# A change to a kernel

A Trainium2 kernel in raw Bass. Each change is traced through the code before it is run; then its result is given, and at the end why.

## The inputs

From the reference program:

~~~python
kernel_name = 'mk_lm_tower_d1_tok_ids1024_r4_0fcf2e'
~~~

The reference program's inputs, by name, type and shape:

~~~text
x: int32 [8, 512]
L0_tok_emb: float32 [8000, 256]
L0_attn_Wk: float32 [256, 1024]
L0_attn_Wv: float32 [256, 1024]
L0_attn_Wo: float32 [1024, 256]
L0_attn_gate: float32 [16, 2]
L0_attn_freqs: float32 [16, 64]
L0_ffn_w1: float32 [1024, 256]
L0_ffn_conv_w: float32 [1024, 1, 3]
L0_ffn_conv_b: float32 [1024]
L0_ffn_w2: float32 [256, 1024]
~~~

## The kernel

This version passes the check below. Parts that the changes do not touch are left out, as marked.

~~~python
from contextlib import ExitStack
import numpy as np
import concourse.bass as bass
from concourse import mybir
F32 = mybir.dt.float32
F16 = mybir.dt.float16
I32 = mybir.dt.int32
U32 = mybir.dt.uint32
ALU = mybir.AluOpType
ACT = mybir.ActivationFunctionType
AX = mybir.AxisListType
P = 128
SEQS, T, D, C = 8, 512, 256, 1024
VOCAB = 8000
TT = T // P
CT = C // P
DT = D // P
ROWS = SEQS * TT
GROUPS = 4
GC = CT // GROUPS
ROUND = 1.5 * 2.0**23
UNIT = 64.0
ROUND_UNIT = ROUND * UNIT
TURN = 2.0 * np.pi
PHASE = 10.0
KEY_SCALE = float(np.float32(PHASE * UNIT / TURN))
SIN_SCALE = float(np.nextafter(np.float32(TURN / UNIT), np.float32(0)))
TURN_HI = np.floor(TURN * 2**12) / 2**12
TURN_LO = float(np.float32(TURN - TURN_HI))
INV_TURN = float(np.float32(1 / TURN))
PI_DOWN = float(np.nextafter(np.float32(np.pi), np.float32(0)))
HALF_PI = float(np.float32(np.pi / 2))
Q16 = 1536.0
LN_EPS = 1e-5
QUANT_EPS = 1e-5
KEYS = 3
def key_buffer(j):
    return j % KEYS
def key_before(j):
    return max(i for i in range(j - CT, j) if i % CT % KEYS == j % KEYS)
UP = {3: (0, 1, 2), 4: (3, 4, 5), 5: (6, 7, None)}
def up_tiles(j, ffn):
    return UP.get(j, (None,) * 3) if ffn else (None,) * 3
def upto(b, j, per=CT):
    return b * per + (j + 1)
def wait_for(eng, sem, count):
    if isinstance(count, int) and count <= 0:
        return
    eng.wait_ge(sem, count)
def build(nc, tokens, emb, w_key, w_value, w_out, small, w_up, w_down, shape_consts, out):
    with ExitStack() as ctx:
        def sb(name, shape, dt=F32):
            return ctx.enter_context(nc.sbuf_tensor(name, shape, dt))
        def ps(name, shape, dt=F32):
            return ctx.enter_context(nc.psum_tensor(name, shape, dt))
        def sem(name):
            return ctx.enter_context(nc.semaphore(name))
# ... lines 58 to 66 left out
        taps = sb("taps", [P, CT * 3])
# ... lines 68 to 70 left out
        up_w = sb("up_w", [P, DT, C], F16)
# ... lines 72 to 89 left out
        norm2 = sb("norm2", [P, TT, 2])
        rstd2 = sb("rstd2", [P, 2, TT])
        offset2 = sb("offset2", [P, 2, TT])
        aggregate_go = sb("aggregate_go", [P, 1])
        h2 = sb("h2", [P, TT, D])
        x_norm = sb("x_norm", [P, TT, D])
        x_parts = sb("x_parts", [P, 2, DT, T], F16)
        xq_parts = sb("xq_parts", [P, 2, DT, T], F16)
# ... lines 98 to 101 left out
        rot = [sb(f"rot{i}", [P, 4, T]) for i in range(2)]
        att = [sb(f"att{i}", [P, T]) for i in range(2)]
        hid = sb("hid", [P, CT, T])
        hid_q = [sb(f"hid_q{i}", [P, C], F16) for i in range(2)]
        hid_qt = [sb(f"hid_qt{i}", [P, CT, P], F16) for i in range(2)]
        sqrt_diags = sb("sqrt_diags", [P, TT, P])
        amax = sb("amax", [P, TT])
        x_unscale = sb("x_unscale", [P, TT])
        x_scale = sb("x_scale", [P, TT])
        hmax = sb("hmax", [P, TT])
        h_unscale = sb("h_unscale", [P, TT])
# ... lines 113 to 116 left out
        w_scale = sb("w_scale", [P, 2])
        key_stage = prod[0][:, :, :].rearrange("p a t -> p (a t)")
        value_stage = prod[1][:, :, :].rearrange("p a t -> p (a t)")
        mem_flat = [m[:, :, :].rearrange("p a t -> p (a t)") for m in mem]
        up_stage = mem_flat[0][:, 0:DT * C]
        down_stage = mem_flat[1][:, 0:CT * D]
        pos_row = h2[:, 0:2, :].rearrange("p a d -> p (a d)")
        ones = att[0][:, 0:P]
        angles = [rotor[:, g * GC:(g + 1) * GC, 0, :] for g in range(GROUPS)]
        turns = [hid[:, g * GC:(g + 1) * GC, :] for g in range(GROUPS)]
        uv_ps = ps("uv_ps", [P, 2 * T])
        u_ps, v_ps = uv_ps[:, 0:T], uv_ps[:, T:2 * T]
        o_ps = ps("o_ps", [P, TT, D])
        turn_ps = ps("turn_ps", [P, 2 * T])
        hp = [ps(f"hp{i}", [P, T]) for i in range(2)]
        turned_hid = [turn_ps[:, :], uv_ps[:, :]]
        qt_ps = [hp[0][:, :].bitcast(F16), o_ps[:, 0:2, :].rearrange("p a d -> p (a d)").bitcast(F16)]
        down_ps = [hp[1][:, 0:D], o_ps[:, 2, :]]
        def buffer(p, i, buffers):
            return buffers[i % 2 if isinstance(p, int) and p == SEQS - 1 else 0]
        idx_in, key_in, value_in, out_w_in = sem("idx_in"), sem("key_in"), sem("value_in"), sem("out_w_in")
        up_in, down_in, small_in = sem("up_in"), sem("down_in"), sem("small_in")
        encoded = [sem("encoded_first"), sem("encoded_second"), sem("encoded_others")]
        gathered = [sem("gathered_first"), sem("gathered_second"), sem("gathered_others")]
        consts_set, idents_cleared, idents_set = sem("consts_set"), sem("idents_cleared"), sem("idents_set")
        pos_set, pos_ready, angle_ready, turns_rounded, turns_ready = (
            sem("pos_set"), sem("pos_ready"), sem("angle_ready"), sem("turns_rounded"), sem("turns_ready"))
        angle_step, rotor_abs, rotor_ready = sem("angle_step"), sem("rotor_abs"), sem("rotor_ready")
        key_hi, value_hi, weights_split = sem("key_hi"), sem("value_hi"), sem("weights_split")
        abs_summed, abs_total, w_step, ternary, colsum_ready, colsum_set = (
            sem("abs_summed"), sem("abs_total"), sem("w_step"), sem("ternary"), sem("colsum_ready"), sem("colsum_set"))
        zeros_set = sem("zeros_set")
        stats1_ready, norm1_ready, rstd1_step = sem("stats1_ready"), sem("norm1_ready"), sem("rstd1_step")
        x_ready, xt_ready, x_hi, x_rest, x_lo = (
            sem("x_ready"), sem("xt_ready"), sem("x_hi"), sem("x_rest"), sem("x_lo"))
        u_ready, v_ready, round_ready, frac_ready = sem("u_ready"), sem("v_ready"), sem("round_ready"), sem("frac_ready")
        whole_ready = sem("whole_ready")
        abs_ready, trig_ready, prod_ready = sem("abs_ready"), sem("trig_ready"), sem("prod_ready")
        scanned, filled, post_ready, pair_ready, att_ready, out_done = (
            sem("scanned"), sem("filled"), sem("post_ready"), sem("pair_ready"), sem("att_ready"), sem("out_done"))
        roots_set = sem("roots_set")
        h2_ready, stats2_ready, norm2_ready, rstd2_step = (
            sem("h2_ready"), sem("stats2_ready"), sem("norm2_ready"), sem("rstd2_step"))
        x2_ready, quant_step, xq_ready, xqt_ready, xq_hi, xq_rest, xq_lo = (
            sem("x2_ready"), sem("quant_step"), sem("xq_ready"), sem("xqt_ready"), sem("xq_hi"), sem("xq_rest"),
            sem("xq_lo"))
        up_ready, mid_ready, left_ready, conv_ready, hid_ready = (
            sem("up_ready"), sem("mid_ready"), sem("left_ready"), sem("conv_ready"), sem("hid_ready"))
        ht_ready, hscale_step, outscale_ready, hq_ready, qt_ready, qt_copied, down_ready, y_ready = (
            sem("ht_ready"), sem("hscale_step"), sem("outscale_ready"), sem("hq_ready"), sem("qt_ready"),
            sem("qt_copied"), sem("down_ready"), sem("y_ready"))
        out_bank, last_pair, last_turned = sem("out_bank"), sem("last_pair"), sem("last_turned")
        stored = sem("stored")
        def h_tile(b, i, n=1):
            return h[:, bass.ds((b * TT + i) * D, n * D)]
        block = ctx.enter_context(nc.Block())
        @block.sync
        def _(sp):
# ... lines 175 to 189 left out
            def store(b):
                wait_for(sp, y_ready, upto(b, TT - 1, TT))
                sp.dma_start(out[:, bass.ds(b * TT * D, TT * D)], h_tile(b, 0, TT)).then_inc(stored, 16)
            with sp.Fori(0, SEQS) as b:
                store(b)
            sp.wait_ge(stored, 16 * SEQS)
        @block.gpsimd
        def _(pool):
# ... lines 198 to 200 left out
            pool.memset(minus_ident16[:, :], 0.0).then_inc(idents_cleared, 1)
            pool.iota(hid[:, CT - 1, :].bitcast(I32), pattern=[[1, T]], base=0, channel_multiplier=0).then_inc(pos_set, 1)
            def gather(b):
                part = min(b, 2)
                if b <= 2:
                    pool.wait_ge(encoded[part], 16)
                for i in range(b * TT, (b + 1) * TT):
                    pool.indirect_dma_start(
                        out=h[:, i * D:(i + 1) * D], out_offset=None, in_=emb,
                        in_offset=bass.IndirectOffsetOnAxis(ap=idx[:, i:i + 1].bitcast(U32), axis=0),
                        bounds_check=VOCAB - 1, oob_is_err=True, compute_op=ALU.add).then_inc(gathered[part], 16)
            def rsqrt(norm, rstd, step, base):
                shifted, result = rstd[:, 0, :], rstd[:, 1, :]
                pool.tensor_tensor(shifted, norm[:, :, 1], c_eps[:, :], ALU.add).then_inc(step, 1)
                wait_for(pool, step, base + 1)
                pool.tensor_tensor(result, shifted, c_minus_half[:, :], ALU.pow).then_inc(step, 1)
            def scales(norm, rstd, offset, step, base):
                rsqrt(norm, rstd, step, base)
                minus_mean, result = offset[:, 0, :], offset[:, 1, :]
                pool.tensor_tensor(minus_mean, norm[:, :, 0], c_minus_one[:, :], ALU.mult).then_inc(step, 1)
                wait_for(pool, step, base + 3)
                pool.tensor_tensor(result, minus_mean, rstd[:, 1, :], ALU.mult).then_inc(step, 1)
            def norm1_scales(b):
                wait_for(pool, norm1_ready, b + 1)
                wait_for(pool, x_ready, b)
                scales(norm1, rstd1, offset1, rstd1_step, b * 4)
            def norm2_scales(p):
                wait_for(pool, norm2_ready, p + 1)
                scales(norm2, rstd2, offset2, rstd2_step, p * 4)
# ... lines 230 to 239 left out
            def fill(b, j):
                wait_for(pool, scanned, upto(b, j))
                m, q = mem[j % 2], prod[j % 2]
                pool.tensor_tensor(m[:, :, 1:T + 1:2], m[:, :, 0:T:2], q[:, :, 0:T:2], ALU.add).then_inc(filled, 1)
            def add_parts(b, j):
                wait_for(pool, post_ready, upto(b, j))
                r = rot[j % 2]
                pool.tensor_tensor(r[:, 0:2, :], r[:, 0:2, :], r[:, 2:4, :], ALU.add).then_inc(pair_ready, 1)
                wait_for(pool, pair_ready, upto(b, j))
                wait_for(pool, out_done, upto(b, j - 2))
                pool.tensor_tensor(att[j % 2][:, :], r[:, 0, :], r[:, 1, :], ALU.add).then_inc(att_ready, 1)
            def sequence(b, ffn, more):
                for j in range(CT):
                    if ffn and j == 0:
                        add_parts(b - 1, CT - 1)
                    fill(b, j)
                    if ffn and j == 1:
                        norm2_scales(b - 1)
                    if more and j == 1:
                        norm1_scales(b + 1)
                    if j > 0:
                        add_parts(b, j - 1)
# ... lines 262 to 267 left out
        def _(act):
            act.preload_act_table_set("silu_and_others")
            act.wait_ge(pos_set, 1)
            act.activation(pos_row[:, :], hid[:, CT - 1, :].bitcast(I32), ACT.Copy).then_inc(pos_ready, 1)
            act.wait_ge(small_in, 16)
            act.wait_ge(pos_ready, 1)
            for g in range(GROUPS):
# ... lines 275 to 277 left out
                act.wait_ge(angle_ready, g + 1)
                act.activation(turns[g], angles[g], ACT.Copy, scale=INV_TURN, bias=ROUND).then_inc(turns_rounded, 1)
                act.wait_ge(turns_rounded, g + 1)
                act.activation(turns[g], turns[g], ACT.Copy, bias=-ROUND).then_inc(turns_ready, 1)
            act.wait_ge(key_in, 16)
            act.activation(key_w[:, 0, :, :].rearrange("p k c -> p (k c)"), key_stage, ACT.Copy,
                           scale=KEY_SCALE).then_inc(key_hi, 1)
            def turns_again(g):
                act.wait_ge(angle_step, 2 * (g + 1))
                act.activation(turns[g], angles[g], ACT.Copy, scale=INV_TURN, bias=ROUND).then_inc(turns_rounded, 1)
                act.wait_ge(turns_rounded, GROUPS + g + 1)
                act.activation(turns[g], turns[g], ACT.Copy, bias=-ROUND).then_inc(turns_ready, 1)
            act.wait_ge(zeros_set, 1)
            def rotor_trig(g):
                act.wait_ge(angle_step, 2 * GROUPS + 2 * (g + 1))
                act.activation(turns[g], angles[g], ACT.Abs).then_inc(rotor_abs, 1)
                act.activation(rotor[:, g * GC:(g + 1) * GC, 1, :], angles[g], ACT.Sin).then_inc(rotor_abs, 1)
                act.wait_ge(rotor_abs, 2 * g + 2)
                act.activation(angles[g], turns[g], ACT.Sin, bias=half_pi[:, :], scale=-1.0).then_inc(rotor_ready, 1)
            def normalise(b):
                for i in range(TT):
                    x = act.activation(x_norm[:, i, :], h_tile(b, i), ACT.Identity, scale=rstd1[:, 1, i:i + 1],
                                       bias=offset1[:, 1, i:i + 1])
                x.then_inc(x_ready, 1)
            def split_high(b, k):
                wait_for(act, xt_ready, upto(b, k, DT))
                if k == 0:
                    wait_for(act, v_ready, upto(b, -1))
                act.activation(x_parts[:, 0, k, :], uv_ps[:, k * T:(k + 1) * T], ACT.Copy).then_inc(x_hi, 1)
            def split_low(b, k):
                wait_for(act, x_rest, upto(b, k, DT))
                act.activation(x_parts[:, 1, k, :], uv_ps[:, k * T:(k + 1) * T], ACT.Copy).then_inc(x_lo, 1)
            def residual(p):
                final = isinstance(p, int) and p == SEQS - 1
                wait_for(act, scanned, upto(p, CT - 1) if final else upto(p + 1, 0))
                if not final:
                    wait_for(act, out_done, upto(p, CT - 1))
                for i in range(TT):
                    if final and i % 2 == 0:
                        act.wait_ge(out_bank, i // 2 + 1)
                    r = act.activation(h2[:, i, :], o_ps[:, i, :], ACT.Copy, scale=inv_sqrt[:, i:i + 1])
                r.then_inc(h2_ready, 1)
            def normalise2(p):
                wait_for(act, rstd2_step, (p + 1) * 4)
                for i in range(TT):
                    x = act.activation(x_norm[:, i, :], h2[:, i, :], ACT.Identity, scale=rstd2[:, 1, i:i + 1],
                                       bias=offset2[:, 1, i:i + 1])
                x.then_inc(x2_ready, 1)
            def round_x(p):
                wait_for(act, quant_step, p * 4 + 3)
                for i in range(TT):
                    x = act.activation(x_norm[:, i, :], x_norm[:, i, :], ACT.Copy, scale=x_scale[:, i:i + 1], bias=ROUND)
                x.then_inc(quant_step, 1)
            def split_xq_high(p):
                wait_for(act, xqt_ready, p + 1)
                act.activation(xq_parts[:, 0, :, :].rearrange("p k t -> p (k t)"), turn_ps[:, :], ACT.Copy).then_inc(xq_hi, 1)
            def split_xq_low(p):
                wait_for(act, xq_rest, p + 1)
                act.activation(xq_parts[:, 1, :, :].rearrange("p k t -> p (k t)"), turn_ps[:, :], ACT.Copy).then_inc(xq_lo, 1)
            def round_phase(b, j):
                wait_for(act, u_ready, upto(b, j))
                wait_for(act, frac_ready, upto(b, j - 1))
                act.activation(whole[:, :], u_ps[:, :], ACT.Copy, bias=ROUND_UNIT).then_inc(round_ready, 1)
                wait_for(act, round_ready, upto(b, j))
                act.activation(whole[:, :], whole[:, :], ACT.Copy, bias=-ROUND_UNIT).then_inc(whole_ready, 1)
            def trig(b, j):
                k = key[key_buffer(j)]
                wait_for(act, post_ready, upto(b, key_before(j)))
                wait_for(act, frac_ready, upto(b, j))
                act.activation(k[:, 0, 1:T + 1], u_ps[:, :], ACT.Abs).then_inc(abs_ready, 1)
                act.activation(k[:, 1, 1:T + 1], u_ps[:, :], ACT.Sin, scale=SIN_SCALE)
                wait_for(act, abs_ready, upto(b, j))
                act.activation(k[:, 0, 1:T + 1], k[:, 0, 1:T + 1], ACT.Sin, bias=half_pi[:, :],
                               scale=-SIN_SCALE).then_inc(trig_ready, 1)
            def conv_mid(p, i):
                wait_for(act, up_ready, upto(p, i))
                act.activation(hid[:, i, :], hp[i % 2][:, :], ACT.Copy, scale=taps[:, 3 * i + 1:3 * i + 2]).then_inc(mid_ready, 1)
            def silu(p, i):
                wait_for(act, conv_ready, upto(p, i))
                act.activation(hid[:, i, :], hid[:, i, :], ACT.Silu, bias=bias[:, i:i + 1]).then_inc(hid_ready, 1)
            def quantise(p, i):
                wait_for(act, hscale_step, upto(p, i, TT) * 3)
                if i >= 2:
                    wait_for(act, qt_ready, upto(p, i - 2, TT))
                act.activation(hid_q[i % 2][:, :], buffer(p, i, turned_hid), ACT.Copy, bias=Q16,
                               scale=h_scale[:, i:i + 1]).then_inc(hq_ready, 1)
            def copy_qt(p, i):
                wait_for(act, qt_ready, upto(p, i, TT))
                if i >= 2:
                    wait_for(act, down_ready, upto(p, i - 2, TT))
                act.activation(hid_qt[i % 2][:, :, :].rearrange("p c t -> p (c t)"), buffer(p, i, qt_ps),
                               ACT.Copy).then_inc(qt_copied, 1)
            def sequence(b, ffn, more):
                p = b - 1
                for j in range(CT):
# ... lines 373 to 375 left out
                    if ffn and j == 6:
                        copy_qt(p, 0)
                        quantise(p, 1)
                    if more and j == 3:
                        wait_for(act, rstd1_step, (b + 2) * 4)
                    if j < CT - 1:
# ... lines 382 to 384 left out
                        if ffn and j == 2:
                            round_x(p)
                        if before_third is not None:
                            silu(p, before_third)
# ... lines 389 to 438 left out
            act.wait_ge(value_in, 16)
            act.activation(value_w[:, 0, :, :].rearrange("p k c -> p (k c)"), value_stage, ACT.Copy,
                           scale=UNIT).then_inc(value_hi, 1)
            turns_again(2)
            turns_again(3)
            rotor_trig(0)
            round_phase(0, 0)
            trig(0, 0)
            act.wait_ge(out_w_in, 32)
            act.wait_ge(idents_set, 4)
            for i in range(TT):
                d = act.activation(sqrt_diags[:, i, :], ident[:, :], ACT.Copy, scale=unit_sqrt[:, i:i + 1])
            d.then_inc(roots_set, 1)
            act.wait_ge(colsum_ready, 1)
            act.activation(down_colsum[:, :], hp[1][0:1, 0:D], ACT.Copy).then_inc(colsum_set, 1)
            sequence(0, False, True)
            with act.Fori(1, SEQS - 1) as b:
                sequence(b, True, True)
            sequence(SEQS - 1, True, False)
            last = SEQS - 1
            residual(last)
            normalise2(last)
            round_x(last)
            for k in range(DT):
                act.wait_ge(last_turned, k + 1)
                act.activation(xq_parts[:, 0, k, :], turn_ps[:, k * T:(k + 1) * T], ACT.Copy).then_inc(xq_hi, 1)
            for i in range(CT):
                conv_mid(last, i)
                if i:
                    silu(last, i - 1)
            silu(last, CT - 1)
            quantise(last, 0)
            for i in range(1, TT):
                quantise(last, i)
                copy_qt(last, i - 1)
            copy_qt(last, TT - 1)
        @block.tensor
        def _(pe):
            pe.wait_ge(zeros_set, 1)
            pe.wait_ge(abs_summed, 2)
            pe.matmul(hp[0][:, 0:2], ones, abs_sum[:, :], start=True, stop=True).then_inc(abs_total, 1)
            pe.wait_ge(idents_set, 4)
            def turn_half(dest, k):
                for i in range(TT):
                    tr = pe.matmul(dest[:, k * T + i * P:k * T + (i + 1) * P], x_norm[:, i, k * P:(k + 1) * P],
                                   ident[:, :], is_transpose=True, start=i == 0, stop=False, skip_group_check=True)
                return tr
            def take_off(dest, parts, k):
                return pe.matmul(dest[:, k * T:(k + 1) * T], minus_ident16[:, :], parts[:, 0, k, :], start=False,
                                 stop=True, skip_group_check=True)
            def turn_tokens(b, k):
                if k == 0:
                    wait_for(pe, x_ready, b + 1)
                    wait_for(pe, trig_ready, upto(b, -1))
                else:
                    wait_for(pe, prod_ready, upto(b, -1))
                turn_half(uv_ps, k).then_inc(xt_ready, 1)
            def take_off_high(b, k):
                wait_for(pe, x_hi, upto(b, k, DT))
                take_off(uv_ps, x_parts, k).then_inc(x_rest, 1)
            def project(ps_tile, weights, j, signal, more=False):
                n = 0
                for w, x in ((0, 0), (1, 0), (0, 1)):
                    for k in range(DT):
                        mm = pe.matmul(ps_tile[:, :], weights[:, w, k, j * P:(j + 1) * P], x_parts[:, x, k, :],
                                       start=n == 0, stop=n == 3 * DT - 1 and not more,
                                       skip_group_check=more)
                        n += 1
                mm.then_inc(signal, 1)
            def project_key(b, j):
                if j == 0:
                    wait_for(pe, x_lo, upto(b, -1, DT) + DT)
                wait_for(pe, trig_ready, upto(b, j - 1))
                project(u_ps, key_w, j, u_ready, more=True)
            def project_value(b, j):
                wait_for(pe, prod_ready, upto(b, j - 1))
                project(v_ps, value_w, j, v_ready)
            def drop_turns(b, j):
                wait_for(pe, whole_ready, upto(b, j))
                pe.matmul(u_ps[:, :], minus_ident[:, :], whole[:, :], start=False, stop=True,
                          skip_group_check=True).then_inc(frac_ready, 1)
            def weigh_residual(b):
                wait_for(pe, h2_ready, b)
                for i in range(TT):
                    pe.matmul(o_ps[:, i, :], sqrt_diags[:, i, :], h_tile(b, i), start=i % 2 == 0, stop=False,
                              skip_group_check=True)
            def project_out(b, j):
                wait_for(pe, att_ready, upto(b, j))
                for i in range(TT):
                    mm = pe.matmul(o_ps[:, i, :], att[j % 2][:, i * P:(i + 1) * P], out_w[:, j, :],
                                   start=False, stop=j == CT - 1, skip_group_check=True)
                    if isinstance(b, int) and b == SEQS - 1 and j == CT - 1 and i % 2 == 1:
                        mm.then_inc(out_bank, 1)
                if not (isinstance(b, int) and b == SEQS - 1 and j == CT - 1):
                    mm.then_inc(out_done, 1)
            def turn_xq(p):
                wait_for(pe, xq_ready, p + 1)
                turn_half(turn_ps, 0)
                turn_half(turn_ps, 1).then_inc(xqt_ready, 1)
            def take_off_xq(p):
                wait_for(pe, xq_hi, p + 1)
                take_off(turn_ps, xq_parts, 0)
                take_off(turn_ps, xq_parts, 1).then_inc(xq_rest, 1)
            def up(p, i):
                if i == 0:
                    wait_for(pe, xq_lo, p + (DT if isinstance(p, int) and p == SEQS - 1 else 1))
                if i >= 2:
                    wait_for(pe, conv_ready, upto(p, i - 2))
                for x in range(2):
                    for k in range(DT):
                        mm = pe.matmul(hp[i % 2][:, :], up_w[:, k, i * P:(i + 1) * P], xq_parts[:, x, k, :],
                                       start=x == 0 and k == 0, stop=x == 1 and k == DT - 1)
                mm.then_inc(up_ready, 1)
            def turn_hid(p, i):
                two = isinstance(p, int) and p == SEQS - 1
                if i == 0:
                    wait_for(pe, hid_ready, upto(p, CT - 1))
                elif not two:
                    wait_for(pe, hq_ready, upto(p, i - 1, TT))
                elif i >= 2:
                    wait_for(pe, hq_ready, upto(p, i - 2, TT))
                for c in range(CT):
                    tr = pe.transpose(buffer(p, i, turned_hid)[:, c * P:(c + 1) * P], hid[:, c, i * P:(i + 1) * P],
                                      ident[:, :])
                tr.then_inc(ht_ready, 1)
            def turn_q(p, i):
                two = isinstance(p, int) and p == SEQS - 1
                wait_for(pe, hq_ready, upto(p, i, TT))
                if i >= (2 if two else 1):
                    wait_for(pe, qt_copied, upto(p, i - (2 if two else 1), TT))
                for c in range(CT):
                    tr = pe.transpose(buffer(p, i, qt_ps)[:, c * P:(c + 1) * P], hid_q[i % 2][:, c * P:(c + 1) * P],
                                      ident16[:, :])
                tr.then_inc(qt_ready, 1)
            def down(p, i):
                two = isinstance(p, int) and p == SEQS - 1
                wait_for(pe, qt_copied, upto(p, i, TT))
                if i == 0:
                    wait_for(pe, conv_ready, upto(p, CT - 1))
                elif not two or i >= 2:
                    wait_for(pe, y_ready, upto(p, i - (2 if two else 1), TT))
                for c in range(CT):
                    pe.matmul(buffer(p, i, down_ps), hid_qt[i % 2][:, c, :], down_w[:, c, :], start=c == 0, stop=False)
                pe.matmul(buffer(p, i, down_ps), minus_q16[:, :], down_colsum[:, :], start=False,
                          stop=True).then_inc(down_ready, 1)
            def sequence(b, ffn, more):
                p = b - 1
                for j in range(CT):
                    _, second, third = up_tiles(j, ffn)
                    next_first = up_tiles(j + 1, ffn)[0]
                    if ffn and j == 6:
                        turn_hid(p, 1)
                        turn_q(p, 0)
                    if j < CT - 1:
                        project_key(b, j + 1)
                        if second is not None:
                            up(p, second)
                        project_value(b, j + 1)
                        if ffn and j == 6:
                            down(p, 0)
                        drop_turns(b, j + 1)
                        if j == 2:
                            weigh_residual(b)
                        if ffn and j == 2:
                            turn_xq(p)
                            take_off_xq(p)
                    else:
                        if ffn:
                            turn_hid(p, 3)
                        if more:
                            turn_tokens(b + 1, 0)
                        if ffn:
                            turn_q(p, 2)
                        if more:
                            take_off_high(b + 1, 0)
                            turn_tokens(b + 1, 1)
                            take_off_high(b + 1, 1)
                        if ffn:
                            down(p, 2)
                        if more:
                            project_key(b + 1, 0)
                        if ffn:
                            turn_q(p, 3)
                        if more:
                            project_value(b + 1, 0)
                            drop_turns(b + 1, 0)
                        if ffn:
                            down(p, 3)
                    if third is not None:
                        up(p, third)
                    if ffn and j == 6:
                        turn_hid(p, 2)
                        turn_q(p, 1)
                    if ffn and j == 5:
                        turn_hid(p, 0)
                    if j >= 2:
                        project_out(b, j - 2)
                    elif ffn and j == 0:
                        project_out(p, CT - 2)
                        project_out(p, CT - 1)
                    if next_first is not None:
                        up(p, next_first)
                    if ffn and j == 6:
                        down(p, 1)
# ... lines 643 to 651 left out
            for c in range(CT):
                mm = pe.matmul(hp[1][0:1, 0:D], ones16[:, :], down_w[:, c, :], start=c == 0, stop=c == CT - 1)
            mm.then_inc(colsum_ready, 1)
            pe.wait_ge(out_w_in, 32)
            pe.wait_ge(roots_set, 1)
# ... lines 657 to 677 left out
        def _(dve):
# ... lines 679 to 700 left out
            def subtract_turns(g, n, parts):
                dve.wait_ge(turns_ready, n + 1)
                for k, part in enumerate(parts):
                    if k:
                        dve.wait_ge(angle_step, 2 * n + k)
                    dve.scalar_tensor_tensor(angles[g], turns[g], -part, angles[g], ALU.mult, ALU.add).then_inc(angle_step, 1)
            def subtract_again(g):
                subtract_turns(g, GROUPS + g, (TURN,))
                dve.wait_ge(angle_step, 2 * (GROUPS + g) + 1)
                dve.tensor_scalar(angles[g], angles[g], PI_DOWN, -PI_DOWN, ALU.min, ALU.max).then_inc(angle_step, 1)
            def split_weights(w, stage, scale, high):
                dve.wait_ge(high, 1)
                dve.scalar_tensor_tensor(w[:, 1, :, :].rearrange("p k c -> p (k c)"), stage, scale,
                                         w[:, 0, :, :].rearrange("p k c -> p (k c)"), ALU.mult,
                                         ALU.subtract).then_inc(weights_split, 1)
            subtract_turns(0, 0, (TURN_HI, TURN_LO))
            dve.wait_ge(up_in, 16)
            dve.tensor_reduce(abs_sum[:, 0:1], up_stage, AX.X, ALU.add, apply_absolute_value=True).then_inc(abs_summed, 1)
            subtract_turns(1, 1, (TURN_HI, TURN_LO))
            statistics(0)
# ... lines 721 to 724 left out
            dve.wait_ge(down_in, 16)
            dve.tensor_reduce(abs_sum[:, 1:2], down_stage, AX.X, ALU.add, apply_absolute_value=True).then_inc(abs_summed, 1)
            dve.wait_ge(abs_total, 1)
            dve.tensor_scalar(w_mean[:, :], hp[0][:, 0:2], 1.0 / (C * D), QUANT_EPS, ALU.mult, ALU.max).then_inc(w_step, 1)
            dve.wait_ge(w_step, 1)
            dve.reciprocal(w_scale[:, :], w_mean[:, :]).then_inc(w_step, 1)
            dve.tensor_scalar(taps[:, :], taps_in, w_mean[:, 0:1], None, ALU.mult)
            dve.wait_ge(w_step, 2)
            for n, stage in enumerate((up_stage, down_stage)):
                dve.tensor_scalar(stage, stage, w_scale[:, n:n + 1], 1.0, ALU.mult, ALU.min).then_inc(w_step, 1)
            for n, stage in enumerate((up_stage, down_stage)):
                dve.wait_ge(w_step, 3 + n)
                dve.tensor_scalar(stage, stage, -1.0, ROUND, ALU.max, ALU.add).then_inc(w_step, 1)
            subtract_again(1)
            for n, (stage, w) in enumerate(((up_stage, up_w[:, :, :].rearrange("p k c -> p (k c)")),
                                            (down_stage, down_w[:, :, :].rearrange("p c d -> p (c d)")))):
                dve.wait_ge(w_step, 5 + n)
                dve.tensor_scalar(w, stage, ROUND, None, ALU.subtract).then_inc(ternary, 1)
            split_weights(value_w, value_stage, UNIT, value_hi)
            dve.wait_ge(ternary, 2)
# ... lines 745 to 748 left out
            def products(b, j):
                q, k = prod[j % 2], key[key_buffer(j)]
                if isinstance(b, int) and b == 0 and j % GC == 0:
                    dve.wait_ge(rotor_ready, j // GC + 1)
                v = v_ps[:, :].rearrange("p (a t) -> p a t", a=1).broadcast_to([P, 2, T])
                wait_for(dve, v_ready, upto(b, j))
                wait_for(dve, filled, upto(b, j - 2))
                dve.tensor_tensor(q[:, 0:2, :], v, rotor[:, j, :, :], ALU.mult)
                wait_for(dve, trig_ready, upto(b, j))
                dve.tensor_tensor(q[:, 2:4, :], v, k[:, :, 0:T], ALU.mult).then_inc(prod_ready, 1)
            def scans(b, j):
                q, m = prod[j % 2], mem[j % 2]
                wait_for(dve, prod_ready, upto(b, j))
                wait_for(dve, post_ready, upto(b, j - 2))
                for s in range(4):
                    r = dve.tensor_tensor_scan(m[:, s, 2:T + 2:2], q[:, s, 0:T:2], q[:, s, 1:T:2], 0.0, ALU.add, ALU.add)
                r.then_inc(scanned, 1)
            def rotate_back(b, j):
                m, k = mem[j % 2], key[key_buffer(j)]
                wait_for(dve, filled, upto(b, j))
                wait_for(dve, att_ready, upto(b, j - 2))
                r = rot[j % 2]
                dve.scalar_tensor_tensor(r[:, 0:2, :], m[:, 0:2, 1:T + 1], gate[:, j, 0:1], rotor[:, j, :, :],
                                         ALU.mult, ALU.mult)
                dve.scalar_tensor_tensor(r[:, 2:4, :], m[:, 2:4, 1:T + 1], gate[:, j, 1:2], k[:, :, 1:T + 1],
                                         ALU.mult, ALU.mult).then_inc(post_ready, 1)
            def statistics2(p):
                wait_for(dve, h2_ready, p + 1)
                for i in range(TT):
                    r = dve.bn_stats(stats2[:, i, :], h2[:, i, :])
                r.then_inc(stats2_ready, 1)
                wait_for(dve, stats2_ready, p + 1)
                dve.memset(aggregate_go[:, :], 0.0)
                for i in range(TT):
                    r = dve.bn_aggr(norm2[:, i, :], stats2[:, i, :])
                r.then_inc(norm2_ready, 1)
            def scale_x(p):
                wait_for(dve, x2_ready, p + 1)
                dve.tensor_reduce(amax[:, :], x_norm[:, :, :], AX.X, ALU.max, apply_absolute_value=True).then_inc(quant_step, 1)
                wait_for(dve, quant_step, p * 4 + 1)
                dve.tensor_scalar(x_unscale[:, :], amax[:, :], QUANT_EPS, 1.0 / 127.0, ALU.max, ALU.mult).then_inc(quant_step, 1)
                wait_for(dve, quant_step, p * 4 + 2)
                dve.reciprocal(x_scale[:, :], x_unscale[:, :]).then_inc(quant_step, 1)
            def unscale_x(p):
                wait_for(dve, quant_step, p * 4 + 4)
                for i in range(TT):
                    r = dve.tensor_scalar(x_norm[:, i, :], x_norm[:, i, :], ROUND, x_unscale[:, i:i + 1], ALU.subtract, ALU.mult)
                r.then_inc(xq_ready, 1)
            def side_taps(p, i):
                wait_for(dve, mid_ready, upto(p, i))
                dve.scalar_tensor_tensor(hid[:, i, 1:T], hp[i % 2][:, 0:T - 1], taps[:, 3 * i:3 * i + 1], hid[:, i, 1:T],
                                         ALU.mult, ALU.add).then_inc(left_ready, 1)
                wait_for(dve, left_ready, upto(p, i))
                dve.scalar_tensor_tensor(hid[:, i, 0:T - 1], hp[i % 2][:, 1:T], taps[:, 3 * i + 2:3 * i + 3],
                                         hid[:, i, 0:T - 1], ALU.mult, ALU.add).then_inc(conv_ready, 1)
            def hid_scale(p, i):
                n = (p * TT + i) * 3
                wait_for(dve, ht_ready, upto(p, i, TT))
                dve.tensor_reduce(hmax[:, i:i + 1], buffer(p, i, turned_hid), AX.X, ALU.max,
                                  apply_absolute_value=True).then_inc(hscale_step, 1)
                wait_for(dve, hscale_step, n + 1)
                dve.tensor_scalar(h_unscale[:, i:i + 1], hmax[:, i:i + 1], QUANT_EPS, 1.0 / 127.0, ALU.max,
                                  ALU.mult).then_inc(hscale_step, 1)
                wait_for(dve, hscale_step, n + 2)
                dve.reciprocal(h_scale[:, i:i + 1], h_unscale[:, i:i + 1]).then_inc(hscale_step, 1)
                dve.tensor_scalar(out_scale[:, i:i + 1], h_unscale[:, i:i + 1], w_mean[:, 1:2], None,
                                  ALU.mult).then_inc(outscale_ready, 1)
            def finish(p, i):
                wait_for(dve, outscale_ready, upto(p, i, TT))
                wait_for(dve, down_ready, upto(p, i, TT))
                dve.scalar_tensor_tensor(h_tile(p, i), buffer(p, i, down_ps), out_scale[:, i:i + 1], h2[:, i, :], ALU.mult,
                                         ALU.add).then_inc(y_ready, 1)
            def sequence(b, ffn, more):
                p = b - 1
                for j in range(CT):
                    first, second, third = up_tiles(j, ffn)
                    if j > 0 or not ffn:
                        products(b, j)
                    if ffn and j == 2:
                        scale_x(p)
                    if first is not None and j > 3:
                        side_taps(p, first)
                    if ffn and j == 6:
                        hid_scale(p, 1)
                    if ffn and j == 7:
                        finish(p, 1)
                        hid_scale(p, 3)
                    scans(b, j)
                    if ffn and j == 2:
                        unscale_x(p)
                    if first is not None and j == 3:
                        side_taps(p, first)
                    if second is not None:
                        side_taps(p, second)
                    if ffn and j == 1:
                        statistics2(p)
                    if more and j == 0:
                        statistics(b + 1)
                    if j > 0:
                        rotate_back(b, j - 1)
                    if ffn and j == 6:
                        finish(p, 0)
                    if third is not None:
                        side_taps(p, third)
                    if ffn and j == 5:
                        hid_scale(p, 0)
                    if ffn and j == 6:
                        hid_scale(p, 2)
                    if ffn and j == 7:
                        finish(p, 2)
                    if j == 7 and more:
                        rotate_back(b, CT - 1)
                        products(b + 1, 0)
                    if ffn and j == 7:
                        finish(p, 3)
            sequence(0, False, True)
            dve.wait_ge(gathered[2], 16 * TT * (SEQS - 2))
            with dve.Fori(1, SEQS - 1) as b:
                sequence(b, True, True)
            sequence(SEQS - 1, True, False)
            last = SEQS - 1
            rotate_back(last, CT - 1)
            dve.wait_ge(post_ready, upto(last, CT - 1))
            r = rot[(CT - 1) % 2]
            dve.tensor_tensor(r[:, 0:2, :], r[:, 0:2, :], r[:, 2:4, :], ALU.add).then_inc(last_pair, 1)
            dve.wait_ge(last_pair, 1)
            dve.wait_ge(att_ready, upto(last, CT - 2))
            dve.wait_ge(out_done, upto(last, CT - 3))
            dve.tensor_tensor(att[(CT - 1) % 2][:, :], r[:, 0, :], r[:, 1, :], ALU.add).then_inc(att_ready, 1)
            statistics2(last)
            scale_x(last)
            unscale_x(last)
            for k in range(DT):
                dve.wait_ge(xq_hi, last + 1 + k)
                dve.tensor_tensor(xq_parts[:, 1, k, :], turn_ps[:, k * T:(k + 1) * T], xq_parts[:, 0, k, :],
                                  ALU.subtract).then_inc(xq_lo, 1)
            for i in range(CT):
                side_taps(last, i)
            hid_scale(last, 0)
            hid_scale(last, 1)
            for i in range(TT):
                if i < TT - 2:
                    hid_scale(last, i + 2)
                finish(last, i)
def shape_constants():
    pos = np.arange(T, dtype=np.float32)[:, None]
    i = np.arange(D)
    denom = np.power(np.float32(10000.0), (2 * (i // 2)).astype(np.float32) / np.float32(D)).astype(np.float32)
    angle = (pos / denom).astype(np.float32)
    enc = np.where(i % 2 == 0, np.sin(angle), np.cos(angle)).astype(np.float32)
    enc = enc.reshape(TT, P, D).transpose(1, 0, 2).reshape(P, TT * D)
    inv = (1.0 / (UNIT * np.sqrt(np.arange(1, T + 1, dtype=np.float64)))).astype(np.float32).reshape(TT, P).T
    root = (1.0 / inv.astype(np.float64)).astype(np.float32)
    return np.ascontiguousarray(np.concatenate([enc, inv, root], axis=1))
def kernel(x, L0_tok_emb, L0_attn_Wk, L0_attn_Wv, L0_attn_Wo, L0_attn_gate, L0_attn_freqs, L0_ffn_w1,
           L0_ffn_conv_w, L0_ffn_conv_b, L0_ffn_w2):
    import concourse.bacc as bacc
    from concourse.bass_utils import run_bass_kernel_spmd
    def rows_to_partitions(a, tiles):
        a = np.asarray(a)
        return a.reshape(tiles, P, -1).transpose(1, 0, 2).reshape(P, -1)
    head = C // np.asarray(L0_attn_freqs).shape[0]
    small = np.concatenate([
# ... lines 912 to 914 left out
        rows_to_partitions(np.asarray(L0_ffn_conv_b).reshape(C, 1), CT)], axis=1)
# ... lines 916 to 928 left out
    args = [nc.dram_tensor(k, v.shape, mybir.dt.from_np(v.dtype), kind="ExternalInput").ap() for k, v in arrays.items()]
    result = nc.dram_tensor("result", (P, ROWS * D), F32, kind="ExternalOutput").ap()
# ... lines 931 to 935 left out
~~~

## The check

Each version is built for the chip and then run in the instruction-level simulator with its race detector on. The run must end, and the outputs must be finite and agree with the reference within bounds. A version can fail by a data race, a semaphore race, a deadlock, NaN or inf, wrong values, a read of memory that it has not written, or a refusal by the build. The simulator fills memory that was never written with NaN and refuses most reads of bytes that still belong to an earlier tile.

## Change 1, to the kernel above

~~~diff
--- before.py
+++ after.py
@@ -132,6 +132,10 @@
         turned_hid = [turn_ps[:, :], uv_ps[:, :]]
         qt_ps = [hp[0][:, :].bitcast(F16), o_ps[:, 0:2, :].rearrange("p a d -> p (a d)").bitcast(F16)]
         down_ps = [hp[1][:, 0:D], o_ps[:, 2, :]]
+        def up_ps(p, i):
+            if isinstance(p, int) and p == SEQS - 1:
+                return (hp[0], hp[1], u_ps, v_ps)[i % 4][:, :]
+            return hp[i % 2][:, :]
         def buffer(p, i, buffers):
             return buffers[i % 2 if isinstance(p, int) and p == SEQS - 1 else 0]
         idx_in, key_in, value_in, out_w_in = sem("idx_in"), sem("key_in"), sem("value_in"), sem("out_w_in")
@@ -351,7 +355,7 @@
                                scale=-SIN_SCALE).then_inc(trig_ready, 1)
             def conv_mid(p, i):
                 wait_for(act, up_ready, upto(p, i))
-                act.activation(hid[:, i, :], hp[i % 2][:, :], ACT.Copy, scale=taps[:, 3 * i + 1:3 * i + 2]).then_inc(mid_ready, 1)
+                act.activation(hid[:, i, :], up_ps(p, i), ACT.Copy, scale=taps[:, 3 * i + 1:3 * i + 2]).then_inc(mid_ready, 1)
             def silu(p, i):
                 wait_for(act, conv_ready, upto(p, i))
                 act.activation(hid[:, i, :], hid[:, i, :], ACT.Silu, bias=bias[:, i:i + 1]).then_inc(hid_ready, 1)
@@ -457,8 +461,6 @@
             sequence(SEQS - 1, True, False)
             last = SEQS - 1
             residual(last)
-            normalise2(last)
-            round_x(last)
             for k in range(DT):
                 act.wait_ge(last_turned, k + 1)
                 act.activation(xq_parts[:, 0, k, :], turn_ps[:, k * T:(k + 1) * T], ACT.Copy).then_inc(xq_hi, 1)
@@ -542,11 +544,12 @@
             def up(p, i):
                 if i == 0:
                     wait_for(pe, xq_lo, p + (DT if isinstance(p, int) and p == SEQS - 1 else 1))
-                if i >= 2:
-                    wait_for(pe, conv_ready, upto(p, i - 2))
+                buffers = 4 if isinstance(p, int) and p == SEQS - 1 else 2
+                if i >= buffers:
+                    wait_for(pe, conv_ready, upto(p, i - buffers))
                 for x in range(2):
                     for k in range(DT):
-                        mm = pe.matmul(hp[i % 2][:, :], up_w[:, k, i * P:(i + 1) * P], xq_parts[:, x, k, :],
+                        mm = pe.matmul(up_ps(p, i), up_w[:, k, i * P:(i + 1) * P], xq_parts[:, x, k, :],
                                        start=x == 0 and k == 0, stop=x == 1 and k == DT - 1)
                 mm.then_inc(up_ready, 1)
             def turn_hid(p, i):
@@ -796,10 +799,10 @@
                 r.then_inc(xq_ready, 1)
             def side_taps(p, i):
                 wait_for(dve, mid_ready, upto(p, i))
-                dve.scalar_tensor_tensor(hid[:, i, 1:T], hp[i % 2][:, 0:T - 1], taps[:, 3 * i:3 * i + 1], hid[:, i, 1:T],
+                dve.scalar_tensor_tensor(hid[:, i, 1:T], up_ps(p, i)[:, 0:T - 1], taps[:, 3 * i:3 * i + 1], hid[:, i, 1:T],
                                          ALU.mult, ALU.add).then_inc(left_ready, 1)
                 wait_for(dve, left_ready, upto(p, i))
-                dve.scalar_tensor_tensor(hid[:, i, 0:T - 1], hp[i % 2][:, 1:T], taps[:, 3 * i + 2:3 * i + 3],
+                dve.scalar_tensor_tensor(hid[:, i, 0:T - 1], up_ps(p, i)[:, 1:T], taps[:, 3 * i + 2:3 * i + 3],
                                          hid[:, i, 0:T - 1], ALU.mult, ALU.add).then_inc(conv_ready, 1)
             def hid_scale(p, i):
                 n = (p * TT + i) * 3
@@ -818,6 +821,15 @@
                 wait_for(dve, down_ready, upto(p, i, TT))
                 dve.scalar_tensor_tensor(h_tile(p, i), buffer(p, i, down_ps), out_scale[:, i:i + 1], h2[:, i, :], ALU.mult,
                                          ALU.add).then_inc(y_ready, 1)
+            def last_sums(last):
+                rotate_back(last, CT - 1)
+                dve.wait_ge(post_ready, upto(last, CT - 1))
+                r = rot[(CT - 1) % 2]
+                dve.tensor_tensor(r[:, 0:2, :], r[:, 0:2, :], r[:, 2:4, :], ALU.add).then_inc(last_pair, 1)
+                dve.wait_ge(last_pair, 1)
+                dve.wait_ge(att_ready, upto(last, CT - 2))
+                dve.wait_ge(out_done, upto(last, CT - 3))
+                dve.tensor_tensor(att[(CT - 1) % 2][:, :], r[:, 0, :], r[:, 1, :], ALU.add).then_inc(att_ready, 1)
             def sequence(b, ffn, more):
                 p = b - 1
                 for j in range(CT):
@@ -859,6 +871,8 @@
                     if j == 7 and more:
                         rotate_back(b, CT - 1)
                         products(b + 1, 0)
+                    if j == 7 and not more:
+                        last_sums(b)
                     if ffn and j == 7:
                         finish(p, 3)
             sequence(0, False, True)
@@ -867,16 +881,17 @@
                 sequence(b, True, True)
             sequence(SEQS - 1, True, False)
             last = SEQS - 1
-            rotate_back(last, CT - 1)
-            dve.wait_ge(post_ready, upto(last, CT - 1))
-            r = rot[(CT - 1) % 2]
-            dve.tensor_tensor(r[:, 0:2, :], r[:, 0:2, :], r[:, 2:4, :], ALU.add).then_inc(last_pair, 1)
-            dve.wait_ge(last_pair, 1)
-            dve.wait_ge(att_ready, upto(last, CT - 2))
-            dve.wait_ge(out_done, upto(last, CT - 3))
-            dve.tensor_tensor(att[(CT - 1) % 2][:, :], r[:, 0, :], r[:, 1, :], ALU.add).then_inc(att_ready, 1)
             statistics2(last)
+            dve.wait_ge(rstd2_step, last * 4 + 2)
+            for i in range(TT):
+                r = dve.tensor_scalar(x_norm[:, i, :], h2[:, i, :], norm2[:, i, 0:1], rstd2[:, 1, i:i + 1],
+                                      ALU.subtract, ALU.mult)
+            r.then_inc(x2_ready, 1)
             scale_x(last)
+            dve.wait_ge(quant_step, last * 4 + 3)
+            for i in range(TT):
+                r = dve.tensor_scalar(x_norm[:, i, :], x_norm[:, i, :], x_scale[:, i:i + 1], ROUND, ALU.mult, ALU.add)
+            r.then_inc(quant_step, 1)
             unscale_x(last)
             for k in range(DT):
                 dve.wait_ge(xq_hi, last + 1 + k)
~~~

### Trace

1. The hunks in diff order.
   - `up_ps(p, i)`: for p == 7 picks hp[0], hp[1], u_ps or v_ps by i % 4; otherwise hp[i % 2].
   - `conv_mid` (ACT): reads `up_ps(p, i)`.
   - ACT tail: `normalise2(last)` and `round_x(last)` removed, with their waits on rstd2_step 32 and quant_step 31 and their increments of x2_ready and quant_step.
   - `up` (PE): writes `up_ps`, and the conv_ready wait moves from i - 2 to i - 4 for p == 7.
   - `side_taps` (DVE): reads `up_ps`.
   - `last_sums` (DVE): the old tail block as a function, touching rot[1], att[1], last_pair, att_ready.
   - DVE `sequence`: at j == 7 and not more, `last_sums(b)` is called before `finish(p, 3)`.
   - DVE tail: the block goes; two tensor_scalar loops over x_norm arrive, with waits rstd2_step 30 and quant_step 31.

2. Do the four banks have clear first writes? up(7,2) writes u_ps and up(7,3) writes v_ps. The last readers are trig(7,7) on ACT and products(7,7) on DVE. products waits `trig_ready` 64, and scans(7,7) waits `prod_ready` 64. DVE increments xq_lo only later, and up(7,0) waits xq_lo for 7 + 2 = 9. Both readers therefore precede the PE writes. Closed by the xq_lo wait.

3. Is reuse safe within the eight tiles? i = 4 returns to hp[0] and waits conv_ready 56 + 1 = 57; i = 7 returns to v_ps and waits 60. conv_ready for tile i comes from the second side tap, which follows left_ready and mid_ready, so ACT's read has ended too. ACT and DVE do not share a bank: side_taps(i) waits mid_ready(i), and while conv_mid(i + 1) reads, it is in another bank. Each of u_ps and v_ps is 512 fp32, one 2 KiB bank, as the Trainium skill's PSUM page requires for one matmul.

4. Do the later users of uv_ps collide? turn_hid(7,0) waits hid_ready 64, the silu of tile 7, which waits conv_ready 64. turn_hid(7,1) overwrites uv_ps after it on PE. All readers of u_ps and v_ps are done. The sum in u_ps ends with drop_turns, and up begins with start. Closed.

5. New DVE tail, first loop. `norm2[:, i, 0:1]` and `rstd2[:, 1, i:i + 1]` are fp32 [P, 1] pointer scalars in SBUF, legal with SBUF input h2. h2 is covered by statistics2's wait for h2_ready 8. rstd2: with base 28, the shifted add gives 29, pow 30, the minus_mean multiply 31. Could the multiply supply count 30 before pow? The pool waits 29 and then issues pow before the multiply. The skill's GPSIMD page has each core finishing its share of N before N + 1, and an instruction completing once all eight are done, so pow's completion does not fall behind the multiply's. The wait at 30 holds. The pool's own call of norm2_scales(last) lies in left-out lines.

6. Second loop and counts. x2_ready goes from 7 to 8 by DVE itself, and scale_x(7) waits 8. scale_x brings quant_step to 29, 30, 31; the new wait is 31; the loop gives 32; unscale_x waits p * 4 + 4 = 32. Each same-engine read after write has a semaphore wait, which the Trainium skill's VectorE page says DRAIN does not replace. x_norm's previous reader, turn_xq(6) on PE, precedes up(6,0), mid_ready and side_taps(6,0) on DVE. Closed.

7. Does the moved block deadlock? `last_sums(7)` waits post_ready 64 (its own rotate_back), att_ready 63 (pool, add_parts(7,6)) and out_done 62. out_done 62 is project_out(7,5), which on PE at j = 7 stands behind down(6,3). down(6,3) waits y_ready for finish(6,2), which DVE issued earlier, and qt_copied for tile 3, whose scale came from hid_scale(6,3), also earlier. No circle through finish(6,3).

8. What did the old position of the block order? finish(6,3) runs `dve.scalar_tensor_tensor(h_tile(p, i), buffer(p, i, down_ps), out_scale[:, i:i + 1], h2[:, i, :], ...)`, so it reads h2[:, 3, :]. ACT's residual(7) rewrites h2[:, 0..3, :]. Its waits are `scanned` upto(7,7) = 64 and `out_bank` 1 and 2. scans(7,7) is issued before finish(6,1), finish(6,2)'s successors and finish(6,3), so scanned gives no order against finish(6,3).

9. Does out_bank give it? out_bank comes from project_out(7,7), which waits att_ready 64. Before the change, the instruction raising att_ready to 64 stood after finish(6,3) on DVE, so the chain DVE → PE → ACT placed the read first. After it, that instruction is in last_sums, ahead of `if ffn and j == 7: finish(p, 3)`. att_ready 64 can now be posted with finish(6,3) not started. PE then runs project_out(7,7), out_bank reaches 2, and ACT writes h2[:, 3, :].

10. Is there another path? finish(6,3) raises y_ready to 28. Its printed waiters are the store on sync and down, whose next call on it is in the last row (down(7,2)), far later. PE's down(6,3) precedes project_out(7,7), but that orders the producer of down_ps, not DVE's read of h2. For non-final rows residual waits `scanned` upto(p + 1, 0), which does stand behind finish(p - 1, 3); the final branch has no such cover. ACT `sequence` and the PE tail are partly left out; no printed line closes it.

11. Which other accesses of finish(6,3) are exposed? Its hp[1] read is followed by up(7,1), behind xq_lo, still later on DVE. out_scale stays on DVE, whose own wait for stats2_ready 8 in statistics2(7) covers this read before hid_scale(7,3) rewrites it. finish(6,2) and earlier remain ahead of last_sums. Only h2[:, 3, :] is open.

12. Weighing. Banks, counts, operands and progress hold. The one fault is an unordered pair: the DVE read of h2[:, 3, :] in finish(6,3) against the ACT write in residual(7). In time the read probably lands first, since four matmuls and three activations come between, so the values would likely be right; yet no semaphore orders them, and the race detector judges order. Forecast: a data race on h2.

Verdict before the run: it fails with a data race (chance of passing: 13 in 100).

### Result

The version failed with a data race.

~~~text
RaceCondition: Single-core race (core 0)
WRITE(h2) without proper synchronization with prior op READ(h2) which is DVE instruction #999, but this WRITE is only synchronized with DVE instructions through #998.
Prior Instruction I-3157 : DVE TensorScalarPtr wait:S[down_ready]>=28 out=[dt.float32@h_set+6912:[[8192, 128], [1, 256]]] in=[dt.float32@hp1_set:[[512, 128], [1, 256]], dt.float32@out_scale_set+3:[[4, 128], [1, 1]], dt.float32@h2_set+768:[[1024, 128], [1, 256]]] op0=AluOpType.mult reverse0=False op1=AluOpType.add reverse1=False apply_transpose=False is_tensor_scalar_addr=False is_scalar_tensor_tensor=True is_tensor_tensor_scan=False negate_second_output=False  update:S[y_ready]++1
Current Instruction I-1109 : ACT Activation out=[dt.float32@h2_set+768:[[1024, 128], [1, 256]]] in=[dt.float32@o_ps_set+768:[[1024, 128], [1, 256]], 0, dt.float32@roots_set+3:[[8, 128], [1, 1]], 0] func=ActivationFunctionType.Copy  update:S[h2_ready]++1
~~~

## Trying a fix

Steps 8 to 10 found it: I-3157, DVE #999, is finish(6,3), reading h2+768 and raising y_ready to 28; I-1109 is residual(7)'s fourth write, covered only through #998. The final branch must wait y_ready 28, which leaves last_sums where the change put it.

~~~diff
--- before.py
+++ after.py
@@ -315,5 +315,7 @@
                 final = isinstance(p, int) and p == SEQS - 1
                 wait_for(act, scanned, upto(p, CT - 1) if final else upto(p + 1, 0))
-                if not final:
+                if final:
+                    act.wait_ge(y_ready, upto(p - 1, TT - 1, TT))
+                else:
                     wait_for(act, out_done, upto(p, CT - 1))
                 for i in range(TT):
~~~

The new wait is for (7 - 1) * 4 + 4 = 28, raised by finish(6,3) itself, and finish(7,0) raises 29 only behind h2_ready 8. No circle: down(6,3) precedes project_out(7,7) on PE, and copy_qt(6,3) likely stands in ACT's sequence. The remaining risk is a fault hidden so far, chiefly the DVE wait for rstd2_step 30 while the pool's multiply may raise 31. Pool program order should cover it, so a pass is likely. Chance of passing: 85 in 100.

The patched version passed the check.

The run confirms that ordering ACT behind `y_ready` 28 cures the fault (simulator only, not run on a chip) and that the `rstd2_step` wait at 30 passes. "must wait y_ready 28" is too strict about the place: the wait could stand just before write i == 3. At the head it also holds writes 0 to 2, which gives up their overlap with finish(6,3). The place of `copy_qt(6,3)` was a guess at left-out lines, and the call of `project_out(7,7)` stands in left-out lines too.

## Why change 1 failed

A write on another engine must be ordered, directly or through a chain of waits, after a semaphore that is raised by the read or by a later compute instruction or drain on the reader's engine; the code and the message show it. In the kernel above the last `att` add stood behind all of `sequence(SEQS - 1, True, False)` on DVE, and so covered the read. The Trainium skill's architecture page calls the engines independent processors, with unsynced access a real hazard. Whether a chip would lose the data is unclear.

The trace in hindsight. The forecast before the run was right, by the right cause. Steps 8 and 9 decided it.

A clause in step 8 is false: scans(7,7) "is issued before finish(6,1)". At j == 7 the code runs `finish(p, 1)` and `hid_scale(p, 3)` before `scans(b, j)`; scans(7,7) precedes only finish(6,2) and finish(6,3). The finding is untouched.

The result settles step 10's doubt: no left-out line orders the pair. Step 5's count of 30 rested partly on a left-out call, and step 12's timing is a guess. The patched version keeps the four banks, the new DVE loops and the moved block, and passed; for the chip that settles nothing.

To carry over. When a block that raises a semaphore moves earlier on its engine, list every instruction it jumps over and check whether a wait on another engine relied on that semaphore to cover their reads or writes.
